# A change to a kernel

A Trainium2 kernel in raw Bass. Each change is traced through the code before it is run; then its result is given, and at the end why.

## The inputs

From the reference program:

~~~python
kernel_name = 'mk_adj_resnorm_d2_adj_r2_be4c98'
~~~

The reference program's inputs, by name, type and shape:

~~~text
x: float32 [64, 128, 512]
adj: float32 [128, 128]
L0_gnn_bias: float32 [128]
L1_gnn_W_lang: float32 [512, 512]
L1_gnn_W_grav: float32 [512, 512]
L1_gnn_W_V: float32 [512, 512]
L1_gnn_W_O: float32 [512, 512]
L1_gnn_gate_logit: float32 []
L1_gnn_log_sigma: float32 []
~~~

## The kernel

This version passes the check below. Parts that the changes do not touch are left out, as marked.

~~~python
from contextlib import ExitStack
import concourse.bass as bass
from concourse import mybir
F32 = mybir.dt.float32
F16 = mybir.dt.float16
BF16 = mybir.dt.bfloat16
I32 = mybir.dt.int32
ALU = mybir.AluOpType
ACT = mybir.ActivationFunctionType
AX = mybir.AxisListType
ABSMAX = bass.bass_isa.ReduceOp.absmax
P = 128
EXPONENT = 0x7F800000
def wait(eng, sem, value):
    if not isinstance(value, int) or value > 0:
        eng.wait_ge(sem, value)
def build(nc, x, adj, bias, wlT, wgT, wv, woT, gate, log_sigma, out):
    B, L, NODES = x.shape
    assert L == P and NODES % P == 0
    KB = NODES // P
    GB = 4
    NG = B // GB
    K_NEAR = max(int(NODES * 0.3), 1)
    ROUNDS = 2
    FIRST_GUESS, STEPS = 0.525, (0.2, 0.1, 0.05, 0.025)
    CB = 4
    NC = B // CB
    LG = P // CB
    CL = L // LG
    SLOTS = 6
    assert NG % 2 == 0 and NG >= 4 and NC % 2 == 0 and NC > SLOTS + 2
    N4 = GB * P
    X_HAT = 2.0 ** 12
    S_SCALE = 1.0 / (X_HAT * X_HAT * B)
    X_UP, W_UP, A_UP, H_UP, K_UP = 2.0 ** 13, 2.0 ** 14, 2.0 ** 12, 2.0 ** 8, 2.0 ** 14
    XW_DOWN, Z_DOWN, VO_DOWN, V_DOWN = 2.0 ** -17, 2.0 ** -16, 2.0 ** -22, 2.0 ** -16
    CROSS_DOWN = 2.0 ** -13
    ALPHA = 1.0 / (X_UP * W_UP * XW_DOWN * A_UP)
    Z_UNIT = 1.0 / (H_UP * W_UP * Z_DOWN)
    BETA = 1.0 / (H_UP * W_UP * W_UP * VO_DOWN * W_UP * V_DOWN * K_UP)
    TAKEN, SELF, PAD, ABOVE = -1e30, -2e30, -3e30, 1e20
    NORM_EPS, LN_EPS, ROW_EPS = 1e-12, 1e-5, 1e-8
# ... lines 43 to 45 left out
    with ExitStack() as ctx:
        def sb(name, shape, dt=F32):
            return ctx.enter_context(nc.sbuf_tensor(name, shape, dt))
        def sem(name):
            return ctx.enter_context(nc.semaphore(name))
        bank = [ctx.enter_context(nc.psum_tensor(f"bank{i}", [P, 512], F32)) for i in range(8)]
# ... lines 52 to 57 left out
        PARTS = 3
# ... lines 59 to 99 left out
        stats = sb("stats", [P, GB, 6])
        stats2 = sb("stats2", [P, GB, 6])
        mv = sb("mv", [P, GB, 2])
        mv2 = sb("mv2", [P, GB, 2])
        ln1 = sb("ln1", [P, 5, GB])
# ... lines 105 to 107 left out
        KIB = 1024
# ... lines 109 to 122 left out
        TILES = B * L // P
# ... lines 124 to 127 left out
        S = at(176 * KIB, [KB, NODES])
# ... lines 129 to 135 left out
        A = work[:, :, 0:NODES]
# ... lines 137 to 144 left out
        xg = at(0, [GB, NODES])
# ... lines 146 to 164 left out
        names = """consts_made picks_made const_steps small_in bias_in
            sq_ready ssum_ready nrm_ps nrm_in nrm_ready rinv_made rinv_ready spread_ps xn_ready xn_h_ready xn_l_ready gram_ps cross_out gram_full
            S_ready S_turned work_ready work_filled work_23_ready pick_steps need_ready most_ready var_ready deviation_ready more_steps0 more_steps1 rank_made A_ready stream_done
            w_in0 w_in1 w_in2 w_in3 magn_ready magn_x magn_all_ready magn_guarded magn_root scale_steps scale_ready
            adj_h_ready adj_l_ready w_scaled vo_out vo_magn_ready vo_magn_all vo_guarded vo_root vo_steps vo_up w_h_ready w_l_ready vo_ps vo_scaled
            deg_ps deg_steps deg_in deg_root dinv_ready dinv_ps d_ready an_h_ready an_l_ready an_f
            col_exp col_steps col_ready
            x_in x_scaled x_h_ready x_l_ready xw_ps xw_h_ready xw_l_ready mix_ps mixed y_ready stats_ready
            ln1_var ln1_log ln1_exp ln1_steps ln1_ready h_01_ready h_23_ready hT_ps hT_h_ready hT_l_ready
            zl_ps zl_h_ready zl_l_ready zg_ps zg_h_ready zg_l_ready
            gl_ps gg_ps gl_cross_ps gg_cross_ps gl_cross_out gg_cross_out nl_in nl_log nl_exp nl_steps r_ready dg_ready
            part_steps sq_parted rn_parted sq_rows_ps rn_rows_ps sq_rows_ready rn_rows_ready sq_ps rm_ps hk_ready e_ready graph_steps cf_steps cf_ready k_ready kg_ready cl_ready
            v_ps v_h_ready v_l_ready kT_ps kT_h_ready kT_l_ready out_ps y2_ready
            ln2_var ln2_log ln2_exp ln2_steps o_ready stored stats2_ready nl_steps2 stat1_steps stat2_steps""".split()
        s = {n: sem(n) for n in names}
        x_loaded = [sem(f"x_loaded{i}") for i in range(SLOTS)]
        def three(pe, dst, ah, al, bh, bl, start, stop):
            pe.matmul(dst, ah, bh, start=start, stop=False)
            pe.matmul(dst, ah, bl, start=False, stop=False)
            return pe.matmul(dst, al, bh, start=False, stop=stop)
        def h_rows(g, b):
            return s[("h_01_ready", "h_23_ready")[b // (GB // 2)]], g * (GB // 2) + (b % (GB // 2) + 1)
        def per_item(c):
            return c.unsqueeze(2).broadcast_to([P, GB, P])
        def for_items(m):
            return m.unsqueeze(1).broadcast_to([P, GB, P])
        block = ctx.enter_context(nc.Block())
        @block.sync
        def _(sp):
            for c in range(SLOTS):
                sp.dma_start(xc[c], x_chunk[c]).then_inc(x_loaded[c], 16)
            sp.dma_start(adj_sb[:], adj).then_inc(s["small_in"], 16)
            sp.dma_start(bias_c[:], bias).then_inc(s["small_in"], 16)
            sp.dma_start(gate_c[:], gate.broadcast_to([P, 1])).then_inc(s["small_in"], 16)
            sp.dma_start(ls_c[:], log_sigma.broadcast_to([P, 1])).then_inc(s["small_in"], 16)
            for c in range(SLOTS, NC):
                sp.wait_ge(s["xn_l_ready"], c - SLOTS + 1)
                sp.dma_start(xc[c % SLOTS], x_chunk[c]).then_inc(x_loaded[c % SLOTS], 16)
            sp.wait_ge(s["ssum_ready"], NC)
            sp.dma_start(w_raw[0], wlT.rearrange("(k p) e -> p k e", p=P)).then_inc(s["w_in0"], 16)
            sp.dma_start(w_raw[1], wgT.rearrange("(k p) e -> p k e", p=P)).then_inc(s["w_in1"], 16)
            sp.wait_ge(s["xn_l_ready"], NC)
            sp.dma_start(w_raw[2], wv.rearrange("(k p) e -> p k e", p=P)).then_inc(s["w_in2"], 16)
            sp.dma_start(w_raw[3], woT.rearrange("(k p) e -> p k e", p=P)).then_inc(s["w_in3"], 16)
            sp.wait_ge(s["gram_ps"], 4)
            sp.dma_start(xg, x_group[0]).then_inc(s["x_in"], 16)
            def load_x(g):
                sp.wait_ge(s["y_ready"], g * GB)
                sp.wait_ge(s["x_h_ready"], g)
                sp.wait_ge(s["x_l_ready"], g)
                sp.dma_start(xg, x_group[g]).then_inc(s["x_in"], 16)
            def store(g):
                sp.wait_ge(s["o_ready"], g * GB + GB)
                sp.dma_start(out_group[g], y2).then_inc(s["stored"], 16)
            load_x(1)
            load_x(2)
            with sp.Fori(0, NG - 3) as g:
                load_x(g + 3)
                store(g)
            store(NG - 3)
            store(NG - 2)
            for b in range(GB):
                sp.wait_ge(s["o_ready"], (NG - 1) * GB + (b + 1))
                sp.dma_start(out_group[NG - 1][:, b, :], y2[:, b, :]).then_inc(s["stored"], 16)
            sp.wait_ge(s["stored"], 16 * (NG - 1 + GB))
        @block.gpsimd
        def _(pool):
# ... lines 232 to 265 left out
            for c in range(NC):
                pool.wait_ge(s["xn_h_ready"], c + 1)
                o = slice(c * CL, (c + 1) * CL)
                pool.tensor_tensor(xn_l[:, o, :], xc[c % SLOTS], xn_h[:, o, :],
                                   ALU.subtract).then_inc(s["xn_l_ready"], 1)
            def weight_low(i, nth):
                pool.wait_ge(s["w_h_ready"], nth)
                raw, hi, lo = [(w_raw[0], wT_h[0], wT_l[0]), (w_raw[1], wT_h[1], wT_l[1]),
                               (w_raw[2], vo_h[0], vo_l[0]), (w_raw[3], vo_h[1], vo_l[1])][i]
                pool.tensor_tensor(lo, raw, hi, ALU.subtract).then_inc(s["w_l_ready"], 1)
            pool.wait_ge(s["need_ready"], 1)
            pool.partition_all_reduce(most[:], guess[:, 9, :], P, ABSMAX).then_inc(s["most_ready"], 1)
# ... lines 278 to 288 left out
            pool.wait_ge(s["adj_h_ready"], 2)
            pool.tensor_tensor(adj_l[:], adj_sb[:], adj_h[:], ALU.subtract).then_inc(s["adj_l_ready"], 1)
            pool.wait_ge(s["x_h_ready"], 1)
            pool.tensor_tensor(x_l, y, x_h, ALU.subtract).then_inc(s["x_l_ready"], 1)
            pool.wait_ge(s["vo_magn_ready"], 1)
            pool.partition_all_reduce(vo_magn[:, 1:2], vo_magn[:, 0:1], P, ABSMAX).then_inc(s["vo_magn_all"], 1)
            pool.wait_ge(s["vo_magn_all"], 1)
            pool.tensor_scalar(vo_magn[:, 1:2], vo_magn[:, 1:2], 1e-30, None, ALU.max).then_inc(s["vo_guarded"], 1)
            weight_low(0, 3)
            weight_low(1, 4)
            pool.wait_ge(s["w_h_ready"], 5)
            pool.tensor_tensor(wT_l[2], vo_raw, wT_h[2], ALU.subtract).then_inc(s["w_l_ready"], 1)
            def part(g, src, parts, used, steps, done):
                wait(pool, used, g)
                for i, (rest, less) in enumerate([(src, None), (part_rest[:, 0, :], src),
                                                  (part_rest[:, 1, :], part_rest[:, 0, :])]):
                    if i:
                        pool.wait_ge(steps[0], g * 8 + (steps[1] + 2 * i - 1))
                        pool.tensor_tensor(rest, less, parts[:, :, i - 1], ALU.subtract).then_inc(steps[0], 1)
                        pool.wait_ge(steps[0], g * 8 + (steps[1] + 2 * i))
                    pool.tensor_tensor(parts[:, :, i], rest, zero[:], ALU.add).then_inc(done if i == 2 else steps[0], 1)
            def graphs(g):
                pool.wait_ge(s["dg_ready"], g * 2 + 2)
                part(g, cf[:, 1, :], sq_parts, s["sq_rows_ps"], (s["part_steps"], 0), s["sq_parted"])
                pool.wait_ge(s["r_ready"], g + 1)
                pool.wait_ge(s["sq_parted"], g + 1)
                part(g, nl[:, 5, :], rn_parts, s["rn_rows_ps"], (s["part_steps"], 4), s["rn_parted"])
                pool.wait_ge(s["cf_ready"], g + 1)
                wait(pool, s["k_ready"], g)
                pool.tensor_tensor(k_g, a_g, per_item(cf[:, 7, :]), ALU.mult).then_inc(s["kg_ready"], 1)
            graphs(0)
            with pool.Fori(1, NG) as g:
                graphs(g)
        @block.tensor
        def _(pe):
            pe.wait_ge(s["consts_made"], 3)
            pe.wait_ge(s["picks_made"], 3)
            def item_sums(c, slot):
                pe.wait_ge(s["ssum_ready"], c + 1)
                wait(pe, s["nrm_in"], c)
                for k in range(KB):
                    mm = pe.matmul(bank[7][:, k * CB:(k + 1) * CB], ssum[slot][:, k * P:(k + 1) * P], item_of[:],
                                   start=True, stop=True)
                mm.then_inc(s["nrm_ps"], 1)
            def spread(c, slot):
                pe.wait_ge(s["rinv_ready"], c + 1)
                wait(pe, s["xn_ready"], c - 1)
                for k in range(KB):
                    mm = pe.transpose(bank[5 + slot][:, k * P:(k + 1) * P],
                                      rinv_rep[:, k, :], ident[:])
                mm.then_inc(s["spread_ps"], 1)
            def cross_product(r, xh, xl, start, stop):
                mine = slice(r * P, (r + 1) * P)
                pe.matmul(cross_ps[r], xh[:, mine], xl[:, mine], start=start, stop=stop, skip_group_check=True)
# ... lines 343 to 363 left out
            def finish_diagonal(r):
                pe.wait_ge(s["cross_out"], r + 1)
                pe.matmul(bank[r][:, 0:P], ident[:], cross[:, r, :], start=False, stop=False, skip_group_check=True)
                pe.matmul(bank[r][:, 0:P], cross[:, r, :], ident[:], start=False, stop=True,
                          skip_group_check=True).then_inc(s["gram_full"], 1)
            def turn(dst, i, j):
                return pe.transpose(dst, S[:, i, j * P:(j + 1) * P], ident[:])
            def rows_01(c, slot, first=False, last=False):
                if not isinstance(c, int) or c + 2 < NC:
                    spread(c + 2, slot)
                pe.wait_ge(s["xn_l_ready"], c + 1)
                gram(c, (0, 1), first=first, ts=range(0, CL // 2))
                if not isinstance(c, int) or c + 3 < NC:
                    item_sums(c + 3, 1 - slot)
                gram(c, (0, 1), last=last, ts=range(CL // 2, CL))
# ... lines 379 to 410 left out
            def project_x(g):
                pe.wait_ge(s["x_l_ready"], g + 1)
                for b in range(GB):
                    wait(pe, s["zl_l_ready"], g * GB - GB + (b + 1) if not isinstance(g, int) or g > 0 else 0)
                    for k in range(KB):
                        mm = three(pe, bank[b][:, k * P:(k + 1) * P],
                                   x_h[:, b, k * P:(k + 1) * P], x_l[:, b, k * P:(k + 1) * P],
                                   adj_h[:], adj_l[:], start=True, stop=True)
                    mm.then_inc(s["xw_ps"], 1)
            def mix_nodes(g):
                for b in range(GB):
                    pe.wait_ge(s["xw_l_ready"], g * GB + (b + 1))
                    wait(pe, s["zg_l_ready"], g * GB - GB + (b + 1) if not isinstance(g, int) or g > 0 else 0)
                    for k in range(KB):
                        if isinstance(g, int) and g == 0 and b == 0:
                            pe.wait_ge(s["an_l_ready"], k + 1)
                        mm = three(pe, bank[b][:], xw_h[:, b, k, :], xw_l[:, b, k, :],
                                   an_h[:, k, :], an_l[:, k, :], start=(k == 0), stop=(k == KB - 1))
                    mm.then_inc(s["mix_ps"], 1)
            h_bank = [bank[4], bank[5], bank[7], bank[3]]
            def turn_h(g, slot, b):
                pe.wait_ge(*h_rows(g, b))
                if b == 3 and not (isinstance(g, int) and g == 0):
                    pe.wait_ge(s["v_l_ready"], g * GB)
                for k in range(KB):
                    mm = pe.transpose(h_bank[b][:, k * P:(k + 1) * P], h[slot][:, b, k * P:(k + 1) * P], ident[:])
                mm.then_inc(s["hT_ps"], 1)
            def project_z(g, i, freed, done):
                for e in range(KB):
                    wait(pe, freed[0], freed[1] + (e + 1))
                    for k in range(KB):
                        mm = three(pe, bank[e][:], wT_h[i][:, k, e * P:(e + 1) * P], wT_l[i][:, k, e * P:(e + 1) * P],
                                   hT_h[:, k, :, :], hT_l[:, k, :, :], start=(k == 0), stop=(k == KB - 1))
                    mm.then_inc(done, 1)
            def inner_products(i, cross_bank, done):
                for b in range(GB):
                    for e in range(KB):
                        first, last = (b == 0 and e == 0), (b == GB - 1 and e == KB - 1)
                        pe.matmul(bank[4 + i][:, b * P:(b + 1) * P], z_h[i][:, e, b, :], z_h[i][:, e, b, :],
                                  start=first, stop=False)
                        mm = pe.matmul(cross_bank[:, b * P:(b + 1) * P], z_h[i][:, e, b, :], z_l[i][:, e, b, :],
                                       start=first, stop=last)
                mm.then_inc(done, 1)
            def add_cross(i, done):
                pe.matmul(bank[4 + i][:], ident_up[:], gram_cross[i], start=False, stop=False)
                for b in range(GB):
                    mm = pe.matmul(bank[4 + i][:, b * P:(b + 1) * P], gram_cross[i][:, b, :], ident_up[:],
                                   start=False, stop=(b == GB - 1))
                mm.then_inc(done, 1)
            def values(g, b, last_group, ks=range(KB)):
                if ks[0] == 0:
                    if last_group:
                        pe.wait_ge(s["zg_l_ready"], g * GB + (b + 1))
                    else:
                        pe.wait_ge(s["mixed"], g * GB + GB + (b + 1))
                for k in ks:
                    mm = three(pe, bank[b][:], hT_h[:, k, b, :], hT_l[:, k, b, :],
                               wT_h[2][:, k, :], wT_l[2][:, k, :], start=(k == 0), stop=(k == KB - 1))
                if ks[-1] == KB - 1:
                    mm.then_inc(s["v_ps"], 1)
            def part_rows(first, parts, done):
                pe.matmul(bank[6][0:GB * PARTS, first:first + P], parts[:].rearrange("p b i -> p (b i)"), ident_b[:],
                          start=True, stop=True).then_inc(done, 1)
            def along_rows(dst, rows, start, done):
                for b in range(GB):
                    mm = pe.matmul(dst[:, b * P:(b + 1) * P], pick_item[:, b, :], rows[:], start=(start and b == 0),
                                   stop=(b == GB - 1), skip_group_check=True)
                mm.then_inc(done, 1)
            def weighted(g, b):
                pe.wait_ge(s["v_l_ready"], g * GB + (b + 1))
                three(pe, bank[b][:], kT_h[:, b, :], kT_l[:, b, :], v_h[:, b, :], v_l[:, b, :],
                      start=True, stop=True).then_inc(s["out_ps"], 1)
            def body(g, slot, has_next):
                pe.wait_ge(s["hT_l_ready"], g * GB + GB)
                if isinstance(g, int) and g == 0:
                    project_z(g, 0, (s["mixed"], 0), s["zl_ps"])
                else:
                    project_z(g, 0, (s["y2_ready"], g * GB - GB), s["zl_ps"])
                if has_next:
                    project_x(g + 1)
                    project_z(g, 1, (s["xw_l_ready"], g * GB + GB), s["zg_ps"])
                    mix_nodes(g + 1)
                else:
                    project_z(g, 1, (s["zl_l_ready"], g * GB), s["zg_ps"])
                pe.wait_ge(s["zg_l_ready"], g * GB + GB)
                inner_products(1, bank[7], s["gg_cross_ps"])
                pe.wait_ge(s["w_l_ready"], 5)
                values(g, 0, not has_next, range(0, 1))
                pe.wait_ge(s["gg_cross_out"], g + 1)
                add_cross(1, s["gg_ps"])
                wait(pe, s["kT_l_ready"], g)
                inner_products(0, bank[6], s["gl_cross_ps"])
                values(g, 0, not has_next, range(1, 2))
                pe.wait_ge(s["gl_cross_out"], g + 1)
                add_cross(0, s["gl_ps"])
                pe.wait_ge(s["sq_parted"], g + 1)
                part_rows(0, sq_parts, s["sq_rows_ps"])
                values(g, 0, not has_next, range(2, KB))
                pe.wait_ge(s["sq_rows_ready"], g + 1)
                along_rows(bank[5], sq_rows, False, s["sq_ps"])
                values(g, 1, not has_next, range(0, KB // 2))
                pe.wait_ge(s["rn_parted"], g + 1)
                part_rows(P, rn_parts, s["rn_rows_ps"])
                values(g, 1, not has_next, range(KB // 2, KB))
                pe.wait_ge(s["rn_rows_ready"], g + 1)
                along_rows(bank[7], rn_rows, True, s["rm_ps"])
                values(g, 2, not has_next)
                values(g, 3, not has_next)
                pe.wait_ge(s["k_ready"], g + 1)
                for b in range(GB):
                    mm = pe.transpose(bank[6][:, b * P:(b + 1) * P], k_mix[:, b, :], ident[:])
                mm.then_inc(s["kT_ps"], 1)
                if has_next:
                    for b in range(GB):
                        turn_h(g + 1, 1 - slot, b)
                pe.wait_ge(s["kT_l_ready"], g + 1)
                for b in range(GB):
                    if b == GB - 1 and has_next:
                        pe.wait_ge(s["hT_l_ready"], g * GB + 2 * GB)
                    weighted(g, b)
            pe.wait_ge(s["vo_out"], KB)
# ... lines 532 to 558 left out
        def _(act):
            def square(c):
                act.wait_ge(x_loaded[c % SLOTS], 16 * (c // SLOTS + 1))
                wait(act, s["ssum_ready"], c - 1)
                act.activation(sq[c % 2], xc[c % SLOTS], ACT.Square).then_inc(s["sq_ready"], 1)
            def root(c):
                act.wait_ge(s["nrm_in"], c + 1)
                act.activation(sqn[:], sqn[:], ACT.Sqrt).then_inc(s["nrm_ready"], 1)
            def repeat(c):
                act.wait_ge(s["rinv_made"], c + 1)
                wait(act, s["spread_ps"], c)
                act.activation(rinv_rep[:].rearrange("p k (b g) -> p (k b) g", b=CB),
                               rinv[:].rearrange("p k b -> p (k b)").unsqueeze(2).broadcast_to([P, KB * CB, LG]),
                               ACT.Copy).then_inc(s["rinv_ready"], 1)
            def high(c):
                act.wait_ge(s["xn_ready"], c + 1)
                act.activation(xn_h[:, c * CL:(c + 1) * CL, :], xc[c % SLOTS], ACT.Copy).then_inc(s["xn_h_ready"], 1)
# ... lines 576 to 587 left out
            def s_out(dst, src):
                act.activation(dst, src, ACT.Copy, scale=S_SCALE).then_inc(s["S_ready"], 1)
            def cross_out(r):
                act.wait_ge(s["gram_ps"], r + 1)
                act.wait_ge(s["spread_ps"], NC)
                act.activation(cross[:, r, :], cross_ps[r], ACT.Copy).then_inc(s["cross_out"], 1)
# ... lines 594 to 599 left out
            def deviation(pair):
                act.wait_ge(s["var_ready"], pair + 1)
                act.activation(guess[:, 3, :], guess[:, 3, :], ACT.Sqrt).then_inc(s["deviation_ready"], 1)
# ... lines 603 to 618 left out
            def weight_high(i, nth):
                hi = [wT_h[0], wT_h[1], vo_h[0], vo_h[1]][i]
                act.activation(w_raw[i], w_raw[i], ACT.Copy, scale=up[:, i:i + 1]).then_inc(s["w_scaled"], 1)
                act.wait_ge(s["w_scaled"], nth)
                act.activation(hi, w_raw[i], ACT.Copy).then_inc(s["w_h_ready"], 1)
# ... lines 624 to 641 left out
            act.wait_ge(s["x_in"], 16)
            act.activation(y, xg, ACT.Copy, scale=up[:, 5:6]).then_inc(s["x_scaled"], 1)
            act.wait_ge(s["x_scaled"], 1)
            act.activation(x_h, y, ACT.Copy).then_inc(s["x_h_ready"], 1)
            def x_high(g):
                act.wait_ge(s["x_in"], g * 16 + 16)
                wait(act, s["xw_ps"], g * GB)
                act.activation(x_h, xg, ACT.Copy, scale=up[:, 5:6]).then_inc(s["x_h_ready"], 1)
            def xw_high(g):
                for b in range(GB):
                    act.wait_ge(s["xw_ps"], g * GB + (b + 1))
                    act.activation(xw_h[:, b, :, :], bank[b][:], ACT.Copy, scale=XW_DOWN).then_inc(s["xw_h_ready"], 1)
            def add_bias(g):
                for b in range(GB):
                    act.wait_ge(s["mix_ps"], g * GB + (b + 1))
                    if not isinstance(g, int) or g > 0:
                        act.wait_ge(*h_rows(g - 1, b))
                    act.activation(y[:, b, :], bank[b][:], ACT.Identity, scale=c1(ALPHA_C),
                                   bias=bias_c[:]).then_inc(s["mixed"], 1)
            def log_exp(g, t, ready, logged, done):
                act.wait_ge(ready, g + 1)
                act.activation(t[:, 1, :], t[:, 0, :], ACT.Ln).then_inc(logged, 1)
                act.wait_ge(logged, g + 1)
                act.activation(t[:, 2, :], t[:, 1, :], ACT.Exp, scale=-0.5).then_inc(done, 1)
# ... lines 666 to 682 left out
            act.wait_ge(s["small_in"], 64)
            act.activation(c1(T0), gate_c[:], ACT.Exp, scale=-1.0).then_inc(s["col_exp"], 1)
            act.activation(c1(T1), ls_c[:], ACT.Exp, scale=-2.0).then_inc(s["col_exp"], 1)
            act.wait_ge(s["d_ready"], 1)
            add_bias(0)
            log_exp(0, ln1, s["ln1_var"], s["ln1_log"], s["ln1_exp"])
            def second_half(g, slot):
                act.wait_ge(s["ln1_ready"], g + 1)
                for b in range(GB // 2, GB):
                    act.activation(h[slot][:, b, :], y[:, b, :], ACT.Identity, scale=ln1[:, 3, b:b + 1],
                                   bias=ln1[:, 4, b:b + 1]).then_inc(s["h_23_ready"], 1)
            def hT_high(g, b):
                act.wait_ge(s["hT_ps"], g * GB + (b + 1))
                act.activation(hT_h[:, :, b, :], bank[(4, 5, 7, 3)[b]][:].rearrange("p (k n) -> p k n", k=KB),
                               ACT.Copy, scale=H_UP).then_inc(s["hT_h_ready"], 1)
            def body(g, slot, has_next, has_second, has_previous):
                def z_high(i, ps, done, e):
                    act.wait_ge(ps, g * GB + (e + 1))
                    act.activation(z_h[i][:, e, :, :], bank[e][:].rearrange("p (b n) -> p b n", b=GB), ACT.Copy,
                                   scale=Z_DOWN).then_inc(done, 1)
                for e in range(KB):
                    z_high(0, s["zl_ps"], s["zl_h_ready"], e)
                    if e == 1 and has_previous:
                        log_exp(g - 1, ln2, s["ln2_var"], s["ln2_log"], s["ln2_exp"])
                if has_next:
                    xw_high(g + 1)
                for e in range(KB):
# ... lines 710 to 712 left out
                def cross_out(i, ps, cross_bank, done):
                    act.wait_ge(ps, g + 1)
                    act.activation(gram_cross[i], cross_bank[:].rearrange("p (b n) -> p b n", b=GB), ACT.Copy,
                                   scale=CROSS_DOWN).then_inc(done, 1)
# ... lines 717 to 720 left out
                act.wait_ge(s["sq_rows_ps"], g + 1)
                wait(act, s["sq_ps"], g)
                act.activation(sq_rows[:], bank[6][0:GB * PARTS, 0:P], ACT.Copy,
                               scale=-0.5).then_inc(s["sq_rows_ready"], 1)
                log_exp(g, nl, s["nl_in"], s["nl_log"], s["nl_exp"])
                def v_high(b):
                    act.wait_ge(s["v_ps"], g * GB + (b + 1))
                    act.activation(v_h[:, b, :], bank[b][:], ACT.Copy, scale=V_DOWN).then_inc(s["v_h_ready"], 1)
                act.wait_ge(s["sq_ps"], g + 1)
                act.wait_ge(s["hk_ready"], g + 1)
                wait(act, s["graph_steps"], g * 4)
                for b in range(GB):
                    ex = act.activation(e_g[:, b, :], bank[5][:, b * P:(b + 1) * P], ACT.Exp,
                                        scale=c1(KAPPA), bias=cf[:, 0, b:b + 1])
                ex.then_inc(s["e_ready"], 1)
                act.wait_ge(s["rn_rows_ps"], g + 1)
                wait(act, s["rm_ps"], g)
                act.activation(rn_rows[:], bank[6][0:GB * PARTS, P:2 * P], ACT.Copy).then_inc(s["rn_rows_ready"], 1)
                v_high(0)
                v_high(1)
                if has_next:
                    second_half(g + 1, 1 - slot)
                v_high(2)
                v_high(3)
                act.wait_ge(s["kT_ps"], g + 1)
                act.activation(kT_h, bank[6][:].rearrange("p (b n) -> p b n", b=GB), ACT.Copy,
                               scale=K_UP).then_inc(s["kT_h_ready"], 1)
                if has_next:
                    for b in range(GB):
                        hT_high(g + 1, b)
                if has_second:
                    x_high(g + 2)
            second_half(0, 0)
            for b in range(GB):
                hT_high(0, b)
            act.wait_ge(s["vo_up"], 1)
            act.activation(vo_raw, vo_raw, ACT.Copy, scale=vo_scale[:, 3:4]).then_inc(s["vo_scaled"], 1)
            act.wait_ge(s["vo_scaled"], 1)
            act.activation(wT_h[2], vo_raw, ACT.Copy).then_inc(s["w_h_ready"], 1)
            x_high(1)
            body(0, 0, True, True, False)
            with act.Fori(0, NG // 2 - 2) as j:
                for t in (1, 2):
                    body(j * 2 + t, t % 2, True, True, True)
            body(NG - 3, (NG - 3) % 2, True, True, True)
            body(NG - 2, (NG - 2) % 2, True, False, True)
            body(NG - 1, (NG - 1) % 2, False, False, True)
            log_exp(NG - 1, ln2, s["ln2_var"], s["ln2_log"], s["ln2_exp"])
        @block.vector
        def _(dve):
            def sum_squares(c):
                dve.wait_ge(s["sq_ready"], c + 1)
                wait(dve, s["nrm_ps"], c - 1)
                dve.tensor_reduce(ssum[c % 2], sq[c % 2].rearrange("p l n -> p n l"), AX.X,
                                  ALU.add).then_inc(s["ssum_ready"], 1)
            def squared_norms(c):
                dve.wait_ge(s["nrm_ps"], c + 1)
                wait(dve, s["rinv_made"], c)
                dve.tensor_scalar(sqn[:].rearrange("p k b -> p (k b)"), bank[7][:, 0:KB * CB], NORM_EPS * NORM_EPS,
                                  0.0, ALU.max, ALU.max, accum_out=chunk_max[:, c:c + 1]).then_inc(s["nrm_in"], 1)
            def inverse_norms(c):
                dve.wait_ge(s["nrm_ready"], c + 1)
                wait(dve, s["rinv_ready"], c)
                dve.reciprocal(rinv[:], sqn[:]).then_inc(s["rinv_made"], 1)
            def normalise(c):
                dve.wait_ge(s["spread_ps"], c + 1)
                dve.wait_ge(s["sq_ready"], c + 1)
                dve.scalar_tensor_tensor(xc[c % SLOTS], xc[c % SLOTS], X_HAT,
                                         bank[5 + c % 2][:].unsqueeze(1).broadcast_to([P, CL, NODES]),
                                         ALU.mult, ALU.mult).then_inc(s["xn_ready"], 1)
# ... lines 791 to 807 left out
            def fill_work(r, done):
                dve.wait_ge(s["S_ready"], done)
                dve.tensor_copy(work[:, r, 0:NODES], S[:, r, :]).then_inc(s["work_ready"], 1)
                dve.wait_ge(s["work_ready"], 1 + 2 * r + 1)
                dve.tensor_tensor(work[:, r, r * P:(r + 1) * P], work[:, r, r * P:(r + 1) * P], self_mark[:],
                                  ALU.add).then_inc(s["work_ready"], 1)
            def x_low(g):
                dve.wait_ge(s["x_h_ready"], g + 1)
                dve.scalar_tensor_tensor(x_l, xg, up[:, 5:6], x_h, ALU.mult,
                                         ALU.subtract).then_inc(s["x_l_ready"], 1)
            def xw_low(g):
                for b in range(GB):
                    dve.wait_ge(s["xw_h_ready"], g * GB + (b + 1))
                    dve.scalar_tensor_tensor(xw_l[:, b, :, :], bank[b][:].rearrange("p (k n) -> p k n", k=KB),
                                             XW_DOWN, xw_h[:, b, :, :], ALU.mult,
                                             ALU.subtract).then_inc(s["xw_l_ready"], 1)
            MEAN, D, VAR, DEV, T, HIGH, COUNT, U, V, NEED, LEFT = range(11)
            def pick(pair, n, between=lambda: None):
# ... lines 826 to 834 left out
                for t in range(2):
                    dve.bn_stats(row_stats[:, t, :], S[:, r0 + t, :]).then_inc(ps, 1)
                n += 2
                dve.wait_ge(ps, n)
# ... lines 839 to 957 left out
            def keep(pair, picked):
                for t in range(2):
                    r = 2 * pair + t
                    dve.wait_ge(s["pick_steps"], picked)
                    dve.scalar_tensor_tensor(A[:, r, :], work[:, r, 0:NODES], TAKEN, S[:, r, :],
                                             ALU.is_equal, ALU.mult).then_inc(s["A_ready"], 1)
# ... lines 964 to 967 left out
            def scales():
                dve.wait_ge(s["magn_root"], 1)
                dve.tensor_scalar(pw[:].bitcast(I32), magn_all[:].bitcast(I32), EXPONENT, None,
                                  ALU.bitwise_and).then_inc(ss, 1)
                dve.wait_ge(ss, 1)
                dve.reciprocal(ipw[:], pw[:]).then_inc(ss, 1)
                dve.wait_ge(ss, 2)
                dve.tensor_scalar(up[:, 0:5], ipw[:, 0:5], W_UP, None, ALU.mult).then_inc(s["scale_ready"], 1)
                dve.tensor_scalar(up[:, 5:6], ipw[:, 5:6], X_UP, None, ALU.mult).then_inc(s["scale_ready"], 1)
# ... lines 977 to 1019 left out
            for i in range(KB):
                dve.scalar_tensor_tensor(A[:, i, :], A[:, i, :], dinv_col[:, i:i + 1], bank[6][:], ALU.mult,
                                         ALU.mult).then_inc(s["an_f"], 1)
                if i:
                    dve.wait_ge(s["an_h_ready"], i)
                    dve.tensor_tensor(an_l[:, i - 1, :], A[:, i - 1, :], an_h[:, i - 1, :],
                                      ALU.subtract).then_inc(s["an_l_ready"], 1)
            dve.wait_ge(s["an_h_ready"], KB)
            dve.tensor_tensor(an_l[:, KB - 1, :], A[:, KB - 1, :], an_h[:, KB - 1, :],
                              ALU.subtract).then_inc(s["an_l_ready"], 1)
            cs = s["col_steps"]
            dve.scalar_tensor_tensor(c1(ALPHA_C), c1(D_POW), ALPHA, c1(D_POW), ALU.mult, ALU.mult).then_inc(cs, 1)
# ... lines 1032 to 1049 left out
            def newton(g, t, exped, steps, dst, per):
                dve.wait_ge(exped, g + 1)
                dve.scalar_tensor_tensor(t[:, 3, :], t[:, 0, :], -0.5, t[:, 2, :], ALU.mult, ALU.mult).then_inc(steps, 1)
                dve.wait_ge(steps, g * per + 1)
                dve.tensor_tensor(t[:, 4, :], t[:, 3, :], t[:, 2, :], ALU.mult).then_inc(steps, 1)
                dve.wait_ge(steps, g * per + 2)
                return dve.scalar_tensor_tensor(dst, t[:, 4, :], 1.5, t[:, 2, :], ALU.add, ALU.mult)
            def moments(g, st, m, var, ready, ln):
                dve.wait_ge(s["consts_made"], 4)
                dve.wait_ge(ready, g * GB + GB)
                for b in range(GB):
                    ag = dve.bn_aggr(m[:, b, :], st[:, b, :])
                ag.then_inc(s["stats_ready"] if m is mv else s["stats2_ready"], 1)
                dve.wait_ge(s["stats_ready"] if m is mv else s["stats2_ready"], g + 1)
                dve.tensor_scalar(ln[:, 0, :], m[:, :, 1], LN_EPS, None, ALU.add).then_inc(var, 1)
            def residual(g):
                for b in range(GB):
                    dve.wait_ge(s["mixed"], g * GB + (b + 1))
                    dve.tensor_tensor(y[:, b, :], y[:, b, :], xg[:, b, :], ALU.add).then_inc(s["y_ready"], 1)
                    if b:
                        dve.wait_ge(s["y_ready"], g * GB + b)
                        dve.bn_stats(stats[:, b - 1, :], y[:, b - 1, :]).then_inc(s["stat1_steps"], 1)
                dve.wait_ge(s["y_ready"], g * GB + GB)
                dve.bn_stats(stats[:, GB - 1, :], y[:, GB - 1, :]).then_inc(s["stat1_steps"], 1)
                moments(g, stats, mv, s["ln1_var"], s["stat1_steps"], ln1)
            def first_norm(g, slot):
                newton(g, ln1, s["ln1_exp"], s["ln1_steps"], ln1[:, 3, :], 3).then_inc(s["ln1_steps"], 1)
                dve.wait_ge(s["ln1_steps"], g * 3 + 3)
                dve.scalar_tensor_tensor(ln1[:, 4, :], mv[:, :, 0], -1.0, ln1[:, 3, :], ALU.mult,
                                         ALU.mult).then_inc(s["ln1_ready"], 1)
                for b in range(GB // 2):
                    dve.tensor_scalar(h[slot][:, b, :], y[:, b, :], mv[:, b, 0:1], ln1[:, 3, b:b + 1], ALU.subtract,
                                      ALU.mult).then_inc(s["h_01_ready"], 1)
            def second_norm(g):
                newton(g, ln2, s["ln2_exp"], s["ln2_steps"], ln2[:, 3, :], 3).then_inc(s["ln2_steps"], 1)
                dve.wait_ge(s["ln2_steps"], g * 3 + 3)
                for b in range(GB):
                    dve.tensor_scalar(y2[:, b, :], y2[:, b, :], mv2[:, b, 0:1], ln2[:, 3, b:b + 1], ALU.subtract,
                                      ALU.mult).then_inc(s["o_ready"], 1)
            def second_residual(g, slot, has_previous):
                if has_previous:
                    dve.wait_ge(s["stored"], g * 16)
                for b in range(GB):
                    dve.wait_ge(s["out_ps"], g * GB + (b + 1))
                    dve.scalar_tensor_tensor(y2[:, b, :], bank[b][:], c1(BETA_C), h[slot][:, b, :], ALU.mult,
                                             ALU.add).then_inc(s["y2_ready"], 1)
                    if b:
                        dve.wait_ge(s["y2_ready"], g * GB + b)
                        dve.bn_stats(stats2[:, b - 1, :], y2[:, b - 1, :]).then_inc(s["stat2_steps"], 1)
                dve.wait_ge(s["y2_ready"], g * GB + GB)
                dve.bn_stats(stats2[:, GB - 1, :], y2[:, GB - 1, :]).then_inc(s["stat2_steps"], 1)
                moments(g, stats2, mv2, s["ln2_var"], s["stat2_steps"], ln2)
            def hT_low(g, b):
                dve.wait_ge(s["hT_h_ready"], g * GB + (b + 1))
                dve.scalar_tensor_tensor(hT_l[:, :, b, :], bank[(4, 5, 7, 3)[b]][:].rearrange("p (k n) -> p k n", k=KB),
                                         H_UP, hT_h[:, :, b, :], ALU.mult,
                                         ALU.subtract).then_inc(s["hT_l_ready"], 1)
            def body(g, slot, has_next, has_second, has_previous):
                def z_low(i, hi, done, e):
                    dve.wait_ge(hi, g * GB + (e + 1))
                    dve.scalar_tensor_tensor(z_l[i][:, e, :, :], bank[e][:].rearrange("p (b n) -> p b n", b=GB),
                                             Z_DOWN, z_h[i][:, e, :, :], ALU.mult,
                                             ALU.subtract).then_inc(done, 1)
                for e in range(KB):
                    z_low(0, s["zl_h_ready"], s["zl_l_ready"], e)
                    if e == 1 and has_previous:
                        second_norm(g - 1)
                if has_next:
                    xw_low(g + 1)
                for e in range(KB):
                    z_low(1, s["zg_h_ready"], s["zg_l_ready"], e)
                if has_next:
                    residual(g + 1)
                gl = bank[4][:].rearrange("p (b n) -> p b n", b=GB)
                gg = bank[5][:].rearrange("p (b n) -> p b n", b=GB)
                gs = s["graph_steps"]
                dve.wait_ge(s["gg_ps"], g + 1)
                dve.tensor_tensor(diag_g, gg, for_items(ident[:]), ALU.mult).then_inc(s["dg_ready"], 1)
                dve.wait_ge(s["dg_ready"], g * 2 + 1)
                dve.tensor_reduce(cf[:, 1, :], diag_g, AX.X, ALU.add).then_inc(s["dg_ready"], 1)
                dve.wait_ge(s["dg_ready"], g * 2 + 2)
                dve.tensor_scalar(cf[:, 0, :], cf[:, 1, :], c1(HK), None, ALU.mult).then_inc(s["hk_ready"], 1)
                dve.wait_ge(s["gl_ps"], g + 1)
                dve.tensor_tensor(diag_l, gl, for_items(ident[:]), ALU.mult).then_inc(s["nl_steps"], 1)
                dve.wait_ge(s["nl_steps"], g * 2 + 1)
                dve.tensor_reduce(nl[:, 5, :], diag_l, AX.X, ALU.add).then_inc(s["nl_steps"], 1)
                dve.wait_ge(s["nl_steps"], g * 2 + 2)
                dve.tensor_scalar(nl[:, 0, :], nl[:, 5, :], 1e-18, None, ALU.max).then_inc(s["nl_in"], 1)
                dve.scalar_tensor_tensor(t_l, gl, 0.0, for_items(mask[:]), ALU.max, ALU.mult).then_inc(gs, 1)
                newton(g, nl, s["nl_exp"], s["nl_steps2"], nl[:, 3, :], 3).then_inc(s["nl_steps2"], 1)
                dve.wait_ge(s["nl_steps2"], g * 3 + 3)
                dve.tensor_scalar(nl[:, 5, :], nl[:, 3, :], c1(CAP_C), None, ALU.min).then_inc(s["r_ready"], 1)
                def v_low(b):
                    dve.wait_ge(s["v_h_ready"], g * GB + (b + 1))
                    dve.scalar_tensor_tensor(v_l[:, b, :], bank[b][:], V_DOWN, v_h[:, b, :], ALU.mult,
                                             ALU.subtract).then_inc(s["v_l_ready"], 1)
                if has_next:
                    first_norm(g + 1, 1 - slot)
                fs = s["cf_steps"]
                dve.wait_ge(s["e_ready"], g + 1)
                dve.scalar_tensor_tensor(a_g, e_g, 1.0, for_items(mask[:]), ALU.min, ALU.mult).then_inc(gs, 1)
                dve.wait_ge(gs, g * 4 + 2)
                dve.tensor_reduce(cf[:, 6, :], a_g, AX.X, ALU.add).then_inc(gs, 1)
                dve.wait_ge(gs, g * 4 + 3)
# ... lines 1154 to 1182 left out
                dve.scalar_tensor_tensor(kT_l, bank[6][:].rearrange("p (b n) -> p b n", b=GB), K_UP, kT_h, ALU.mult,
                                         ALU.subtract).then_inc(s["kT_l_ready"], 1)
                if has_next:
                    for b in range(GB):
                        hT_low(g + 1, b)
                second_residual(g, slot, has_previous)
                if has_second:
                    x_low(g + 2)
            residual(0)
            first_norm(0, 0)
            for b in range(GB):
                hT_low(0, b)
            x_low(1)
            body(0, 0, True, True, False)
            with dve.Fori(0, NG // 2 - 2) as j:
                for t in (1, 2):
                    body(j * 2 + t, t % 2, True, True, True)
            body(NG - 3, (NG - 3) % 2, True, True, True)
            body(NG - 2, (NG - 2) % 2, True, False, True)
            body(NG - 1, (NG - 1) % 2, False, False, True)
            second_norm(NG - 1)
def kernel(**inputs):
    import numpy as np
    import concourse.bacc as bacc
    from concourse.bass_utils import run_bass_kernel_spmd as run
    f = {n: np.asarray(a) for n, a in inputs.items()}
    arrays = {
        "x": np.ascontiguousarray(f["x"]),
# ... lines 1211 to 1220 left out
    args = [nc.dram_tensor(f"in_{n}", a.shape, mybir.dt.from_np(a.dtype), kind="ExternalInput").ap()
            for n, a in arrays.items()]
    res = nc.dram_tensor("out_dram", arrays["x"].shape, F32, kind="ExternalOutput").ap()
# ... lines 1224 to 1227 left out
~~~

## The check

Each version is built for the chip and then run in the instruction-level simulator with its race detector on. The run must end, and the outputs must be finite and agree with the reference within bounds. A version can fail by a data race, a semaphore race, a deadlock, NaN or inf, wrong values, a read of memory that it has not written, or a refusal by the build. The simulator fills memory that was never written with NaN and refuses most reads of bytes that still belong to an earlier tile.

## Change 1, to the kernel above

~~~diff
--- before.py
+++ after.py
@@ -170,7 +170,7 @@
             deg_ps deg_steps deg_in deg_root dinv_ready dinv_ps d_ready an_h_ready an_l_ready an_f
             col_exp col_steps col_ready
             x_in x_scaled x_h_ready x_l_ready xw_ps xw_h_ready xw_l_ready mix_ps mixed y_ready stats_ready
-            ln1_var ln1_log ln1_exp ln1_steps ln1_ready h_01_ready h_23_ready hT_ps hT_h_ready hT_l_ready
+            ln1_var ln1_log ln1_exp ln1_steps ln1_ready h_ready hT_ps hT_h_ready hT_l_ready
             zl_ps zl_h_ready zl_l_ready zg_ps zg_h_ready zg_l_ready
             gl_ps gg_ps gl_cross_ps gg_cross_ps gl_cross_out gg_cross_out nl_in nl_log nl_exp nl_steps r_ready dg_ready
             part_steps sq_parted rn_parted sq_rows_ps rn_rows_ps sq_rows_ready rn_rows_ready sq_ps rm_ps hk_ready e_ready graph_steps cf_steps cf_ready k_ready kg_ready cl_ready
@@ -182,8 +182,6 @@
             pe.matmul(dst, ah, bh, start=start, stop=False)
             pe.matmul(dst, ah, bl, start=False, stop=False)
             return pe.matmul(dst, al, bh, start=False, stop=stop)
-        def h_rows(g, b):
-            return s[("h_01_ready", "h_23_ready")[b // (GB // 2)]], g * (GB // 2) + (b % (GB // 2) + 1)
         def per_item(c):
             return c.unsqueeze(2).broadcast_to([P, GB, P])
         def for_items(m):
@@ -296,6 +294,11 @@
             pool.tensor_scalar(vo_magn[:, 1:2], vo_magn[:, 1:2], 1e-30, None, ALU.max).then_inc(s["vo_guarded"], 1)
             weight_low(0, 3)
             weight_low(1, 4)
+            def residual(g):
+                for b in range(GB):
+                    pool.wait_ge(s["mixed"], g * GB + (b + 1))
+                    pool.tensor_tensor(y[:, b, :], y[:, b, :], xg[:, b, :], ALU.add).then_inc(s["y_ready"], 1)
+            residual(0)
             pool.wait_ge(s["w_h_ready"], 5)
             pool.tensor_tensor(wT_l[2], vo_raw, wT_h[2], ALU.subtract).then_inc(s["w_l_ready"], 1)
             def part(g, src, parts, used, steps, done):
@@ -316,9 +319,12 @@
                 pool.wait_ge(s["cf_ready"], g + 1)
                 wait(pool, s["k_ready"], g)
                 pool.tensor_tensor(k_g, a_g, per_item(cf[:, 7, :]), ALU.mult).then_inc(s["kg_ready"], 1)
+            residual(1)
             graphs(0)
-            with pool.Fori(1, NG) as g:
+            with pool.Fori(1, NG - 1) as g:
+                residual(g + 1)
                 graphs(g)
+            graphs(NG - 1)
         @block.tensor
         def _(pe):
             pe.wait_ge(s["consts_made"], 3)
@@ -429,7 +435,7 @@
                     mm.then_inc(s["mix_ps"], 1)
             h_bank = [bank[4], bank[5], bank[7], bank[3]]
             def turn_h(g, slot, b):
-                pe.wait_ge(*h_rows(g, b))
+                pe.wait_ge(s["h_ready"], g * GB + (b + 1))
                 if b == 3 and not (isinstance(g, int) and g == 0):
                     pe.wait_ge(s["v_l_ready"], g * GB)
                 for k in range(KB):
@@ -503,18 +509,20 @@
                 values(g, 0, not has_next, range(1, 2))
                 pe.wait_ge(s["gl_cross_out"], g + 1)
                 add_cross(0, s["gl_ps"])
+                values(g, 0, not has_next, range(2, 3))
                 pe.wait_ge(s["sq_parted"], g + 1)
                 part_rows(0, sq_parts, s["sq_rows_ps"])
-                values(g, 0, not has_next, range(2, KB))
+                values(g, 0, not has_next, range(3, KB))
                 pe.wait_ge(s["sq_rows_ready"], g + 1)
                 along_rows(bank[5], sq_rows, False, s["sq_ps"])
-                values(g, 1, not has_next, range(0, KB // 2))
+                values(g, 1, not has_next)
+                values(g, 2, not has_next, range(0, 1))
                 pe.wait_ge(s["rn_parted"], g + 1)
                 part_rows(P, rn_parts, s["rn_rows_ps"])
-                values(g, 1, not has_next, range(KB // 2, KB))
+                values(g, 2, not has_next, range(1, 2))
                 pe.wait_ge(s["rn_rows_ready"], g + 1)
                 along_rows(bank[7], rn_rows, True, s["rm_ps"])
-                values(g, 2, not has_next)
+                values(g, 2, not has_next, range(2, KB))
                 values(g, 3, not has_next)
                 pe.wait_ge(s["k_ready"], g + 1)
                 for b in range(GB):
@@ -654,8 +662,7 @@
             def add_bias(g):
                 for b in range(GB):
                     act.wait_ge(s["mix_ps"], g * GB + (b + 1))
-                    if not isinstance(g, int) or g > 0:
-                        act.wait_ge(*h_rows(g - 1, b))
+                    wait(act, s["h_ready"], g * GB - GB + (b + 1) if not isinstance(g, int) or g > 0 else 0)
                     act.activation(y[:, b, :], bank[b][:], ACT.Identity, scale=c1(ALPHA_C),
                                    bias=bias_c[:]).then_inc(s["mixed"], 1)
             def log_exp(g, t, ready, logged, done):
@@ -686,11 +693,11 @@
             act.wait_ge(s["d_ready"], 1)
             add_bias(0)
             log_exp(0, ln1, s["ln1_var"], s["ln1_log"], s["ln1_exp"])
-            def second_half(g, slot):
+            def first_norm(g, slot, items):
                 act.wait_ge(s["ln1_ready"], g + 1)
-                for b in range(GB // 2, GB):
+                for b in items:
                     act.activation(h[slot][:, b, :], y[:, b, :], ACT.Identity, scale=ln1[:, 3, b:b + 1],
-                                   bias=ln1[:, 4, b:b + 1]).then_inc(s["h_23_ready"], 1)
+                                   bias=ln1[:, 4, b:b + 1]).then_inc(s["h_ready"], 1)
             def hT_high(g, b):
                 act.wait_ge(s["hT_ps"], g * GB + (b + 1))
                 act.activation(hT_h[:, :, b, :], bank[(4, 5, 7, 3)[b]][:].rearrange("p (k n) -> p k n", k=KB),
@@ -733,13 +740,15 @@
                     ex = act.activation(e_g[:, b, :], bank[5][:, b * P:(b + 1) * P], ACT.Exp,
                                         scale=c1(KAPPA), bias=cf[:, 0, b:b + 1])
                 ex.then_inc(s["e_ready"], 1)
+                if has_next:
+                    first_norm(g + 1, 1 - slot, range(0, GB // 2))
                 act.wait_ge(s["rn_rows_ps"], g + 1)
                 wait(act, s["rm_ps"], g)
                 act.activation(rn_rows[:], bank[6][0:GB * PARTS, P:2 * P], ACT.Copy).then_inc(s["rn_rows_ready"], 1)
                 v_high(0)
                 v_high(1)
                 if has_next:
-                    second_half(g + 1, 1 - slot)
+                    first_norm(g + 1, 1 - slot, range(GB // 2, GB))
                 v_high(2)
                 v_high(3)
                 act.wait_ge(s["kT_ps"], g + 1)
@@ -750,7 +759,7 @@
                         hT_high(g + 1, b)
                 if has_second:
                     x_high(g + 2)
-            second_half(0, 0)
+            first_norm(0, 0, range(GB))
             for b in range(GB):
                 hT_high(0, b)
             act.wait_ge(s["vo_up"], 1)
@@ -1062,24 +1071,16 @@
                 ag.then_inc(s["stats_ready"] if m is mv else s["stats2_ready"], 1)
                 dve.wait_ge(s["stats_ready"] if m is mv else s["stats2_ready"], g + 1)
                 dve.tensor_scalar(ln[:, 0, :], m[:, :, 1], LN_EPS, None, ALU.add).then_inc(var, 1)
-            def residual(g):
-                for b in range(GB):
-                    dve.wait_ge(s["mixed"], g * GB + (b + 1))
-                    dve.tensor_tensor(y[:, b, :], y[:, b, :], xg[:, b, :], ALU.add).then_inc(s["y_ready"], 1)
-                    if b:
-                        dve.wait_ge(s["y_ready"], g * GB + b)
-                        dve.bn_stats(stats[:, b - 1, :], y[:, b - 1, :]).then_inc(s["stat1_steps"], 1)
-                dve.wait_ge(s["y_ready"], g * GB + GB)
-                dve.bn_stats(stats[:, GB - 1, :], y[:, GB - 1, :]).then_inc(s["stat1_steps"], 1)
+            def row_stats_1(g):
+                for b in range(GB):
+                    dve.wait_ge(s["y_ready"], g * GB + (b + 1))
+                    dve.bn_stats(stats[:, b, :], y[:, b, :]).then_inc(s["stat1_steps"], 1)
                 moments(g, stats, mv, s["ln1_var"], s["stat1_steps"], ln1)
-            def first_norm(g, slot):
+            def first_factors(g):
                 newton(g, ln1, s["ln1_exp"], s["ln1_steps"], ln1[:, 3, :], 3).then_inc(s["ln1_steps"], 1)
                 dve.wait_ge(s["ln1_steps"], g * 3 + 3)
                 dve.scalar_tensor_tensor(ln1[:, 4, :], mv[:, :, 0], -1.0, ln1[:, 3, :], ALU.mult,
                                          ALU.mult).then_inc(s["ln1_ready"], 1)
-                for b in range(GB // 2):
-                    dve.tensor_scalar(h[slot][:, b, :], y[:, b, :], mv[:, b, 0:1], ln1[:, 3, b:b + 1], ALU.subtract,
-                                      ALU.mult).then_inc(s["h_01_ready"], 1)
             def second_norm(g):
                 newton(g, ln2, s["ln2_exp"], s["ln2_steps"], ln2[:, 3, :], 3).then_inc(s["ln2_steps"], 1)
                 dve.wait_ge(s["ln2_steps"], g * 3 + 3)
@@ -1119,7 +1120,7 @@
                 for e in range(KB):
                     z_low(1, s["zg_h_ready"], s["zg_l_ready"], e)
                 if has_next:
-                    residual(g + 1)
+                    row_stats_1(g + 1)
                 gl = bank[4][:].rearrange("p (b n) -> p b n", b=GB)
                 gg = bank[5][:].rearrange("p (b n) -> p b n", b=GB)
                 gs = s["graph_steps"]
@@ -1129,6 +1130,8 @@
                 dve.tensor_reduce(cf[:, 1, :], diag_g, AX.X, ALU.add).then_inc(s["dg_ready"], 1)
                 dve.wait_ge(s["dg_ready"], g * 2 + 2)
                 dve.tensor_scalar(cf[:, 0, :], cf[:, 1, :], c1(HK), None, ALU.mult).then_inc(s["hk_ready"], 1)
+                if has_next:
+                    first_factors(g + 1)
                 dve.wait_ge(s["gl_ps"], g + 1)
                 dve.tensor_tensor(diag_l, gl, for_items(ident[:]), ALU.mult).then_inc(s["nl_steps"], 1)
                 dve.wait_ge(s["nl_steps"], g * 2 + 1)
@@ -1143,8 +1146,6 @@
                     dve.wait_ge(s["v_h_ready"], g * GB + (b + 1))
                     dve.scalar_tensor_tensor(v_l[:, b, :], bank[b][:], V_DOWN, v_h[:, b, :], ALU.mult,
                                              ALU.subtract).then_inc(s["v_l_ready"], 1)
-                if has_next:
-                    first_norm(g + 1, 1 - slot)
                 fs = s["cf_steps"]
                 dve.wait_ge(s["e_ready"], g + 1)
                 dve.scalar_tensor_tensor(a_g, e_g, 1.0, for_items(mask[:]), ALU.min, ALU.mult).then_inc(gs, 1)
@@ -1188,8 +1189,8 @@
                 second_residual(g, slot, has_previous)
                 if has_second:
                     x_low(g + 2)
-            residual(0)
-            first_norm(0, 0)
+            row_stats_1(0)
+            first_factors(0)
             for b in range(GB):
                 hT_low(0, b)
             x_low(1)
~~~

### Trace

1. The hunks in order.
   - Names: `h_01_ready` and `h_23_ready` become one semaphore, `h_ready`; `h_rows` goes.
   - Pool: new `residual(0)`, `residual(1)`, and `residual(g + 1)` in a loop now `Fori(1, NG - 1)`, then `graphs(NG - 1)`. Touches `mixed`, `y_ready`, `y`, `xg`.
   - PE: `turn_h` waits `h_ready`; the `values` pieces are cut differently (banks 0, 1, 2).
   - ACT: `add_bias` waits `h_ready`; `second_half` becomes `first_norm(g, slot, items)`, rows 0-1 placed after `e_ready`, rows 2-3 where they were, all four for group 0.
   - DVE: `residual` becomes `row_stats_1`; `first_norm` becomes `first_factors`, moved ahead of the `gl_ps` wait.
   - Lines 710-712, 717-720 and 1154-1182 of the bodies are unseen.

2. Pool trips. Is every group added exactly once? `residual(0)` and `residual(1)` precede `graphs(0)`. Trip g=1 runs `residual(2)`, `graphs(1)`; trip g=NG-2 runs `residual(NG-1)`, `graphs(NG-2)`; then `graphs(NG - 1)`. Each `residual` adds 4 to `y_ready`, on Pool only, so group g ends at 4g+4. `load_x(g)` waits `g * GB`, which is group g-1 finished. The counts agree.

3. Start-up on Pool. Can `residual(0)` stop something it depends on? It waits `mixed` 1..4 from `add_bias(0)`. Ahead of it Pool waits for `w_h_ready` 3 and 4. The ACT lines printed after `add_bias(0)` raise `w_h_ready` only once, for `wT_h[2]`, so counts 3 and 4 come earlier unless an unseen line says otherwise. Behind it Pool waits `w_h_ready` 5, which ACT gives after `first_norm(0, 0, range(GB))` and `hT_high(0, b)`. Those need `ln1_ready` 1, from `row_stats_1(0)`, from `y_ready` 4, from `residual(0)`, which already stands in front of the `w_h_ready` 5 wait. With the two swapped there would be a cycle; in this order there is none.

4. Steady state, g=1. Pool: `residual(2)` needs `mixed` 9..12. ACT `add_bias(2)` needs `mix_ps` 9..12 and `h_ready` 5..8. The latter come from `first_norm(1, ...)` in body 0, which is two rows after `e_ready` and two after `v_high(1)`. PE issues `mix_nodes(2)` inside body 1 before `inner_products`, with no wait on `graphs(1)`. Pool reaches `residual(2)` after `graphs(0)`, whose last wait is `cf_ready` 1, raised in DVE body 0. No cycle.

5. DVE order in body g. `row_stats_1(g + 1)` blocks on Pool, then `gg_ps`, then `first_factors(g + 1)` blocks on `ln1_exp` g+2 before `gl_ps`. Does ACT reach that `log_exp` without `nl_in`? No printed ACT body line issues the ln1 `log_exp` for the next group, so it must be in 710-712 or 717-720, both before `sq_rows_ps`. At worst it stands behind both cross copies. `gl_cross_ps` needs PE work after `gg_cross_out`, `kT_l_ready` g and `mixed`; none of these needs DVE past `first_factors(g + 1)`. The earlier position therefore closes without a loop. ACT's new `first_norm` after `e_ready` waits `ln1_ready` g+2, raised before `gl_ps`, so it is met before `nl_in` was.

6. `y`. Writers are ACT `add_bias`, then Pool in place after `mixed`. Readers are `bn_stats` after `y_ready` g*4+b+1 and ACT `first_norm` after `ln1_ready`. The overwrite by `add_bias(g+1)` row b waits `h_ready` g*4+b+1, raised by ACT alone in rows 0, 1, 2, 3, since items 0-1 always precede 2-3 on the one queue. That activation follows `ln1_ready`, which follows all four `bn_stats` through `stat1_steps`. Reuse of `y` is ordered.

7. `xg` on Pool has no own `x_in` wait. Is the load visible? `mixed` rests on `mix_ps`, on the xw pieces, on `x_h_ready`, on ACT's `x_in` wait. The next load waits `y_ready`, `x_h_ready` and `x_l_ready`, one for each reader. For group 0, `y` is scratch for the scaled input; Pool reads it into `x_l`, and `project_x(0)` waits `x_l_ready`, before `mixed`. Both operands and the output are SBUF, legal on GpSimd. Every Pool operand here comes from another engine, so the Trainium skill's GPSIMD warning that consecutive Pool instructions are no barrier between cores does not bite.

8. `ln1` and `mv`. `first_factors(g+1)` overwrites rows 3 and 4, which ACT reads as pointer scale and bias for group g. It waits `ln1_exp` g+2, and before that `y_ready` g*4+8, hence `mixed`, hence `h_ready` g*4+4: all four readers finished. Rows 1 and 2 are rewritten by ACT `log_exp(g+1)` after `ln1_var`, which follows DVE's `ln1_steps` g*3+3 wait. The new DVE neighbours have their own waits: `newton` waits each step, and the row 3 result is waited before row 4 is formed. The bias is -mean times r, so `y * r + bias` is the removed subtract-multiply; rows 2-3 already used it.

9. `h[1 - slot]` rows 0-1 now come from ACT. Last readers were `turn_h(g-1)` and `second_residual(g-1)`. The latter ends with a `y2_ready` wait on DVE, in front of the DVE work that raises `ln1_ready` g+2, for which ACT waits. PE's reads lie further back in the same chain. Closed.

10. A wait that went away: `turn_h` took `h_01_ready` from DVE, raised after DVE's `t_l` read of `bank[4]`. Now `ln1_ready` is raised before that read, so `h_ready` no longer covers `bank[4]`. Can `turn_h(g+1, ., 0)` write `bank[4]` under DVE's read? PE first waits `k_ready` g+1, then transposes into `bank[6]`, then calls `turn_h`. The line raising `k_ready` is in the unseen DVE part, but Pool raises `kg_ready` only after `cf_ready` g+1, which needs DVE past `t_l`; `v_l_ready` guards bank 3 as before. Were `k_ready` raised without the graph product it would not be a mixing result at all; the order holds on what is printed. For `turn_h(0)`, `ln1_ready` follows the DVE start-up work ahead of it.

11. PE cuts. A `bank[b][:]` copy into `y` makes NODES 512, so KB = 4. Item 0: ranges (0,1), (1,2), (2,3), (3,4). Item 1: whole. Item 2: (0,1), (1,2), (2,4). Each has one `start` at k=0, one `stop` and one `v_ps` at k=3, in item order. The matmuls in between go to banks 4 to 7, so no zero region of bank 0 or 2 is cleared. The first piece of item 2 waits `mixed` g*4+7, or `zg_l_ready` g*4+3 in the last group; neither depends on `rn_parted`.

12. Aliasing at the start: `vo_raw` is still read by Pool after `w_h_ready` 5, and `residual(1)` follows it on Pool, so later DVE and ACT work is held more tightly than before.

13. Weighing. Nothing found stays open. The riskiest new access is PE's `turn_h` write to `bank[4]` now that `h_ready` no longer covers DVE's `t_l` read; `pe.wait_ge(s["k_ready"], g + 1)` closes it. The second is Pool's in-place write of `y`, closed by the `mixed` and `h_ready` chain. The residual doubt lies in the unseen body lines. The forecast is a pass.

Verdict before the run: it passes the check (chance of passing: 89 in 100).

### Result

The version passed the check.

## Why change 1 passed

A near version deadlocked:

~~~text
DeadlockException: Deadlock detected!
simulate(): machine quiescent with 65 timeline(s) still parked — deadlock:
  core 0 I-1625: parked on SemWait { wait: SyncWait { sync_type: semaphore, id: 188, ant_name: Some("h_ready"), wait_mode: sem_ge_imm, wait_value: Some(1), wait_reg: None }, receive_overhead_ns: 29 }
  core 0 I-233: parked on SemWait {
~~~

From that version to this one:

~~~diff
--- before.py
+++ after.py
@@ -295,4 +295,9 @@
             weight_low(0, 3)
             weight_low(1, 4)
+            def residual(g):
+                for b in range(GB):
+                    pool.wait_ge(s["mixed"], g * GB + (b + 1))
+                    pool.tensor_tensor(y[:, b, :], y[:, b, :], xg[:, b, :], ALU.add).then_inc(s["y_ready"], 1)
+            residual(0)
             pool.wait_ge(s["w_h_ready"], 5)
             pool.tensor_tensor(wT_l[2], vo_raw, wT_h[2], ALU.subtract).then_inc(s["w_l_ready"], 1)
@@ -315,9 +320,4 @@
                 wait(pool, s["k_ready"], g)
                 pool.tensor_tensor(k_g, a_g, per_item(cf[:, 7, :]), ALU.mult).then_inc(s["kg_ready"], 1)
-            def residual(g):
-                for b in range(GB):
-                    pool.wait_ge(s["mixed"], g * GB + (b + 1))
-                    pool.tensor_tensor(y[:, b, :], y[:, b, :], xg[:, b, :], ALU.add).then_inc(s["y_ready"], 1)
-            residual(0)
             residual(1)
             graphs(0)
~~~

The easiest place to break is Pool's start-up. Pool runs in program order and now owns `residual(0)`, the only source of `y_ready` 1 to 4. DVE's `row_stats_1(0)` waits for those counts and raises `ln1_var`. ACT's `log_exp(0, ...)` then raises `ln1_exp`, DVE's `first_factors(0)` raises `ln1_ready`, and ACT's `first_norm(0, 0, range(GB))` raises `h_ready` 1 to 4. Only after that and the `hT_high(0, b)` calls does ACT issue `act.activation(wT_h[2], vo_raw, ACT.Copy)`, the fifth `w_h_ready`.

In this version `residual(0)` stands before `pool.wait_ge(s["w_h_ready"], 5)`, so the chain runs. In the near version it stood after that wait. Pool then waited for ACT, ACT for DVE, and DVE for Pool's own later add. The message shows an instruction parked on `h_ready` with `wait_value: Some(1)`, likely `turn_h(0, ..., 0)` on PE, downstream of that cycle. The message does not print the Pool wait; the code gives it. The deciding rule, that a wait must not precede on its own queue the work its increment depends on, comes from the code.

In the loop, `residual(g + 1)` precedes `graphs(g)`. The `y` overwrite is held by `wait(act, s["h_ready"], ...)`.

On a chip. No chip run of this version is shown, and a pass in the simulator leaves that open.

The trace in hindsight. The forecast was right. Step 3 decided it: it traced `w_h_ready` 5 back to `residual(0)` and said "With the two swapped there would be a cycle", which is the near version's deadlock. Step 3 also rested on left-out lines for `w_h_ready` 3 and 4; step 5 on unseen ACT lines for the ln1 `log_exp` of the next group; step 10 on the unseen line that raises `k_ready`. The pass settles these for the simulated run. Step 10 had a printed closer as well: PE waits `rn_parted` g+1 in the same body, Pool raises it after `r_ready` g+1, and DVE issues that after the `t_l` read of `bank[4]`.

To carry over. When work moves to another engine's in-order queue, take each wait already on that queue and trace its increment back; if it needs the moved work, the moved work must stand before that wait, start-up code included.
